# Cross-attention, then a top-two mixture-of-experts layer with two shared experts

A Trainium2 kernel in raw Bass, and a series of changes to it. Each change is traced through the code, then its result is given.

The kernel projects queries and keys, applies attention with a max-subtracted softmax, normalises, and scores each token against eight experts and a shared-expert gate. Tokens are scattered into `slots_dram` in a row region per expert, and a block table made on the vector engine drives loads of 23 blocks of 128 rows, handled as 12 pairs. The tensor engine transposes and multiplies, with weights and activations split into a high and a low part; the scalar engine evacuates PSUM and applies SiLU, the vector engine forms products and low parts, and GpSimd scatters rows in and results out. The shared experts run in two halves of 512 tokens and are added to `x1` by `base`, after which `finish` adds the two routed results. All eight PSUM banks are reused by several phases, and counted semaphores order the engines.

## The inputs

The reference program's inputs, by name, type and shape:

~~~text
x: float32 [4, 256, 256]
ctx_1024: float32 [4, 256, 128]
L0_xattn_Wq: float32 [128, 128]
L0_xattn_bq: float32 [128]
L0_xattn_Wk: float32 [128, 128]
L0_xattn_bk: float32 [128]
L0_ffn_gate_w: float32 [8, 256]
L0_ffn_w_gate: float32 [8, 128, 256]
L0_ffn_w_up: float32 [8, 128, 256]
L0_ffn_w_down: float32 [8, 256, 128]
L0_ffn_sh_gate: float32 [256, 256]
L0_ffn_sh_up: float32 [256, 256]
L0_ffn_sh_down: float32 [256, 256]
L0_ffn_se_gate_w: float32 [1, 256]
~~~

## The kernel

This version passes the check below. Parts that the changes do not touch are left out, as marked.

~~~python
from contextlib import ExitStack
import numpy as np
import concourse.bass as bass
from concourse import mybir
P = 128
B = 4
L = 256
D = 128
E = 8
LT = L // P
KT = L // P
NT = B * LT
HB = 2
N = HB * L
HALVES = B // HB
SH = 2
UNITS = E + SH
R = E + 2
WU = 3 * L
EPS = 1e-5
WARM = 7
STAGES = 5
EROWS = B * L + P
ROW = L + 8
BLOCKS = 2 * B * L // P + E - 1
PAIRS = (BLOCKS + 1) // 2
JB = 2 * PAIRS
NXG = 6
NY = 3
PLACES = 2 * B * L
RSQRT_SEED = float(0x5F1FFFF9)
RSQRT_STEPS = 9
RSQRT_A, RSQRT_B = 0.703952253, 2.38924456
# ... lines 34 to 38 left out
ALU = mybir.AluOpType
ACT = mybir.ActivationFunctionType
AX = mybir.AxisListType
def xattn_moe_kernel(nc, proj, x, router, ffn, slots_dram, routed_dram, out):
    with ExitStack() as ctx:
        def sb(name, shape, dt=F32):
            return ctx.enter_context(nc.sbuf_tensor(name, shape, dt))
        def sem(name):
            return ctx.enter_context(nc.semaphore(name))
        bank = [ctx.enter_context(nc.psum_tensor(f"bank{i}", [P, 512], F32)) for i in range(8)]
        proj_sb = sb("proj_sb", [P, 2 + 2 * D + B * L])
        x_sb = sb("x_sb", [P, NT, L])
        router_sb = sb("router_sb", [P, KT, R])
        router_parts = sb("router_parts", [P, KT, 2, R], F32R)
        ffn_sb = sb("ffn_sb", [P, STAGES, WU])
        ffn_hi = sb("ffn_hi", [P, UNITS, WU], F32R)
        ffn_lo = sb("ffn_lo", [P, UNITS, WU], F32R)
        ident = sb("ident", [P, P])
        zeros = sb("zeros", [P, ROW])
        warm = sb("warm", [P, N], BF16)
        iota8 = sb("iota8", [P, 2 * LT, E])
        before = sb("before", [P, P], BF16)
        ones = sb("ones", [P, P], BF16)
        ones8 = sb("ones8", [P, E])
        no_region = sb("no_region", [P, E], BF16)
        block_no = sb("block_no", [P, JB])
        block_row = sb("block_row", [P, JB])
        lane = sb("lane", [P, 1])
        qT = sb("qT", [P, B * L])
        kT = sb("kT", [P, B * L])
        stats = sb("stats", [P, NT, 6])
# ... lines 70 to 97 left out
        unread, unread_in = sb("unread", [P, 1]), sb("unread_in", [P, 1])
        picks = sb("picks", [P, NT, 2, E])
        tally = sb("tally", [P, B, LT + 1, E], BF16)
        sel = sb("sel", [P, LT, 2, E])
        slot = sb("slot", [P, NT, 2], I32)
        count = sb("count", [P, E + 1])
        pad_of = sb("pad_of", [P, E], I32)
        blocks_up = sb("blocks_up", [P, E], I32)
        blocks_of = sb("blocks_of", [P, E], I32)
        blocks_to = sb("blocks_to", [P, E])
        past = sb("past", [P, JB, E])
        row_step = sb("row_step", [P, E])
        row_terms = sb("row_terms", [P, JB, E])
        row_sum = sb("row_sum", [P, JB])
        row_of = sb("row_of", [P, JB], I32)
        expert_of = sb("expert_of", [P, JB], I32)
        left_step = sb("left_step", [P, E])
        left_terms = sb("left_terms", [P, JB, E])
# ... lines 116 to 135 left out
        router_split, ffn_hi_ready, ffn_split = sem("router_split"), sem("ffn_hi_ready"), sem("ffn_split")
        qk_ready, q_stored, k_stored = sem("qk_ready"), sem("q_stored"), sem("k_stored")
        xT_ready, xT_stored = sem("xT_ready"), sem("xT_stored")
        shift_ready, xr_ready = sem("shift_ready"), sem("xr_ready")
        energy_ready, nmax_ready, exp_ready = sem("energy_ready"), sem("nmax_ready"), sem("exp_ready")
        prob_ready, probT_ready, probT_stored = sem("prob_ready"), sem("probT_ready"), sem("probT_stored")
        xm_ready, x1_ready = sem("xm_ready"), sem("x1_ready")
        xn_ready, rows_ready = sem("xn_ready"), sem("rows_ready")
        xnT_ready, xnT_hi_ready, xnT_lo_ready = sem("xnT_ready"), sem("xnT_hi_ready"), sem("xnT_lo_ready")
        score_ready, margin_ready, tanh_ready = sem("score_ready"), sem("margin_ready"), sem("tanh_ready")
        score_read, prefix_read = sem("score_read"), sem("prefix_read")
        picked_ready, prefix_ready, slot_ready = sem("picked_ready"), sem("prefix_ready"), sem("slot_ready")
        pads_known, padded, zeros_ready = sem("pads_known"), sem("padded"), sem("zeros_ready")
        table_ready, scattered = sem("table_ready"), sem("scattered")
        sh_gate_ready, sh_up_ready = sem("sh_gate_ready"), sem("sh_up_ready")
        sh_silu_ready, sh_act_ready = sem("sh_silu_ready"), sem("sh_act_ready")
        sh_hi_ready, sh_lo_ready = sem("sh_hi_ready"), sem("sh_lo_ready")
        sh_out_ready, base_ready = sem("sh_out_ready"), sem("base_ready")
        xgT_ready, xg_hi_ready, xg_lo_ready = sem("xgT_ready"), sem("xg_hi_ready"), sem("xg_lo_ready")
        gu_ready, r_silu_ready, r_act_ready = sem("gu_ready"), sem("r_silu_ready"), sem("r_act_ready")
        actT_ready, r_hi_ready, r_lo_ready = sem("actT_ready"), sem("r_hi_ready"), sem("r_lo_ready")
        y_ready, y_stored, place_ready = sem("y_ready"), sem("y_stored"), sem("place_ready")
        y_sent = [sem(f"y_sent{i}") for i in range(NY)]
        out_ready, out_stored = sem("out_ready"), sem("out_stored")
# ... lines 160 to 168 left out
        CTX = [(0, L), (L, N), (N, B * L)]
        UNIT_ORDER = [E, E + 1] + list(range(E))
        SPLIT_AT = {u: i for i, u in enumerate(UNIT_ORDER)}
        Q_PS = [bank[0][:, 0:L], bank[1][:, 0:L], bank[2][:, :]]
        K_PS = [bank[0][:, L:N], bank[1][:, L:N], bank[3][:, :]]
        XT_BANK = [bank[6], bank[7], bank[0], bank[7]]
        E_BANK = [bank[4], bank[5], bank[1], bank[2]]
        PT_BANK = [bank[6], bank[3], bank[0], bank[7]]
        XM_BANK = [bank[4], bank[5], bank[1], bank[2]]
        XNT_BANK = [bank[6], bank[3], bank[0], bank[7]]
        SCORE_BANK, PREFIX_BANK = bank[4], bank[5]
        SH_GATE = [[bank[6], bank[1]], [bank[0], bank[1]]]
        SH_UP = [[bank[3], bank[2]], [bank[7], bank[2]]]
        SH_OUT = [[bank[6], bank[3]], [bank[0], bank[7]]]
        XG_BANK = [bank[6], bank[3]]
        GU_BANK = [bank[1], bank[2]]
        ACTT_BANK = [bank[4], bank[5]]
        Y_BANK = [bank[0], bank[7]]
        def tiles(ps):
            return ps[:, :].rearrange("p (t n) -> p t n", t=2)
        def scores_of(b):
            return SCORE_BANK[:, b * LT * 2 * R:(b + 1) * LT * 2 * R]
        def prefix_of(t0, t1):
            return PREFIX_BANK[:, t0 * E:t1 * E]
        def blocks_in(p):
            return min(2, BLOCKS - 2 * p)
        def blocks_before(p):
            return min(2 * p, BLOCKS)
        block = ctx.enter_context(nc.Block())
        @block.sync
        def _(sp):
            for i, (c0, c1) in enumerate(((0, C0 + L), (C0 + L, C0 + N), (C0 + N, C0 + B * L))):
                if i == 2:
                    sp.dma_start(router_sb[:], router).then_inc(router_in, 16)
                sp.dma_start(proj_sb[:, c0:c1], proj[:, c0:c1]).then_inc(proj_in[i], 16)
            for i, u in enumerate(UNIT_ORDER):
                if i >= STAGES:
                    sp.wait_ge(ffn_split, i - STAGES + 1)
                sp.dma_start(ffn_sb[:, i % STAGES, :], ffn[u]).then_inc(ffn_in[u], 16)
            sp.wait_ge(zeros_ready, 1)
            sp.dma_start(slots_dram[E * EROWS:(E + 1) * EROWS, :].rearrange("(k p) n -> p k n", p=P), zeros[:].rearrange(
                "p (o n) -> p o n", o=1).broadcast_to([P, EROWS // P, ROW])).then_inc(padded, 16)
            sp.wait_ge(pads_known, 1)
            for e in range(E):
                row = sp.value_load(pad_of[0:1, e:e + 1], min_val=e * EROWS, max_val=(e + 1) * EROWS - P)
                sp.dma_start(slots_dram[bass.ds(row, P), :], zeros[:]).then_inc(padded, 16)
            sp.wait_ge(table_ready, 1)
            sp.wait_ge(scattered, 16 * 2 * NT)
            sp.wait_ge(padded, 16 * (E + 1))
            for j in range(BLOCKS):
                if j >= NXG:
                    sp.wait_ge(xgT_ready, (j - NXG) // 2 + 1)
                    sp.wait_ge(place_ready, (j - NXG) // 2 + 1)
                row = sp.value_load(row_of[0:1, j:j + 1], min_val=0, max_val=(E + 1) * EROWS - P)
                sp.dma_start(xg[:, j % NXG, :], slots_dram[bass.ds(row, P), :]).then_inc(xg_in[j % NXG], 16)
            for i in range(NY):
                mine = [p for p in range(PAIRS) if p % NY == i]
                sp.wait_ge(y_sent[i], 16 * sum(blocks_in(p) for p in mine))
            for i in range(NT):
                sp.dma_start(back[:, i], routed_dram[i * 2 * P:(i + 1) * 2 * P, :].rearrange(
                    "(p a) n -> p a n", a=2)).then_inc(back_in[i], 16)
            for i in range(NT):
                sp.wait_ge(out_ready, i + 1)
                sp.dma_start(out[i], x1[:, i, :]).then_inc(out_stored, 16)
            sp.wait_ge(out_stored, 16 * NT)
        @block.gpsimd
        def _(pool):
            steps = [0]
            def then(ins):
                steps[0] += 1
                ins.then_inc(pool_step, 1)
                pool.wait_ge(pool_step, steps[0])
            def shift_x(b):
                pool.wait_ge(shift_ready, 1)
                for i in range(b * LT, (b + 1) * LT):
                    last = pool.tensor_scalar(xr[:, i, :], x_sb[:, i, :], shift[:, i:i + 1], None, ALU.subtract)
                last.then_inc(xr_ready, 1)
            def split_lo(i):
                u = UNIT_ORDER[i]
                pool.wait_ge(ffn_hi_ready, i + 1)
                pool.tensor_tensor(ffn_lo[:, u, :], ffn_sb[:, i % STAGES, :], ffn_hi[:, u, :].bitcast(F32),
                                   ALU.subtract).then_inc(ffn_split, 1)
            def send_rows(b):
                pool.wait_ge(slot_ready, b + 1)
                pool.wait_ge(rows_ready, b + 1)
                for i in range(b * LT, (b + 1) * LT):
                    for a in range(2):
                        pool.indirect_dma_start(
                            out=slots_dram[:, :], out_offset=bass.IndirectOffsetOnAxis(ap=slot[:, i, a:a + 1], axis=0),
                            in_=rows[:, i, a, :], in_offset=None).then_inc(scattered, 16)
            def send_y(j):
                p, k = j // 2, j % 2
                pool.wait_ge(y_stored, p + 1)
                pool.wait_ge(place_ready, p + 1)
                pool.indirect_dma_start(
                    out=routed_dram[:, :], out_offset=bass.IndirectOffsetOnAxis(ap=place[:, j:j + 1], axis=0),
                    in_=y_sb[:, p % NY, k, :], in_offset=None, bounds_check=PLACES - 1,
                    oob_is_err=False).then_inc(y_sent[p % NY], 16)
            pool.memset(zeros[:], 0.0).then_inc(zeros_ready, 1)
            pool.wait_ge(zeros_ready, 1)
            pool.affine_select(out=ident[:], in_=zeros[:, 0:P], compare_op=ALU.not_equal, fill=1.0, base=0,
                               pattern=[[-1, P]], channel_multiplier=1).then_inc(ident_ready, 1)
            pool.iota(iota8[:], pattern=[[0, 2 * LT], [1, E]], base=0, channel_multiplier=0,
                      allow_small_or_imprecise_dtypes=True)
            pool.affine_select(out=before[:], in_=zeros[:, 0:P], compare_op=ALU.is_ge, fill=1.0, base=0,
                               pattern=[[-1, P]], channel_multiplier=1)
            pool.iota(tally[:, 0, LT, :], pattern=[[EROWS // P, E]], base=0, channel_multiplier=0,
                      allow_small_or_imprecise_dtypes=True)
            pool.iota(no_region[:], pattern=[[-(EROWS // P), E]], base=0, channel_multiplier=0,
                      allow_small_or_imprecise_dtypes=True)
            pool.iota(block_no[:], pattern=[[1, JB]], base=0, channel_multiplier=0,
                      allow_small_or_imprecise_dtypes=True)
            pool.iota(block_row[:], pattern=[[P, JB]], base=0, channel_multiplier=0,
                      allow_small_or_imprecise_dtypes=True)
            pool.iota(lane[:], pattern=[[0, 1]], base=0, channel_multiplier=1,
                      allow_small_or_imprecise_dtypes=True)
            then(pool.memset(rows[:, :, :, L:ROW], 0.0))
            pool.iota(rows[:, :, :, L].bitcast(I32), pattern=[[2 * P, NT], [1, 2]], base=0,
                      channel_multiplier=2).then_inc(const_ready, 1)
            pool.wait_ge(router_in, 16)
            then(pool.tensor_copy(router_parts[:, :, 0], router_sb[:]))
            pool.tensor_tensor(router_parts[:, :, 1], router_sb[:], router_parts[:, :, 0].bitcast(F32),
# ... lines 291 to 308 left out
        def _(act):
            steps = [0]
            for b in range(B):
                tiles_b = slice(b * LT, (b + 1) * LT)
                act.dma_start(x_sb[:, tiles_b, :], x[tiles_b].rearrange("t p n -> p t n")).then_inc(x_in[b], 16)
            def store_qk(i):
                cols = slice(*CTX[i])
                act.wait_ge(qk_ready, 2 * i + 2)
                act.activation(qT[:, cols], Q_PS[i], ACT.Identity, bias=bq).then_inc(q_stored, 1)
                act.activation(kT[:, cols], K_PS[i], ACT.Identity, bias=bk).then_inc(k_stored, 1)
            def store_xT(b):
                act.wait_ge(xT_ready, b + 1)
                act.copy(xT[:, b], tiles(XT_BANK[b])).then_inc(xT_stored, 1)
            def load_table(func):
                act.activation(unread[:], unread_in[:], func)
            def exps(b):
                act.wait_ge(nmax_ready, b + 1)
                for t in range(LT):
                    i = b * LT + t
                    last = act.activation(pexp[:, b, t, :], tiles(E_BANK[b])[:, t, :], ACT.Exp,
                                          bias=nmax[:, i:i + 1], accum_out=psums[:, i:i + 1])
                last.then_inc(exp_ready, 1)
            def store_probT(b):
                act.wait_ge(probT_ready, b + 1)
                if b >= 2:
                    act.wait_ge(xm_ready, b - 1)
                act.copy(probT[:, b % 2], tiles(PT_BANK[b])).then_inc(probT_stored, 1)
            def split_hi(i):
                u = UNIT_ORDER[i]
                act.wait_ge(ffn_in[u], 16)
                act.copy(ffn_hi[:, u, :], ffn_sb[:, i % STAGES, :]).then_inc(ffn_hi_ready, 1)
            def second_rows(b):
                act.wait_ge(xn_ready, b + 1)
                act.wait_ge(const_ready, 1)
                last = act.copy(rows[:, b * LT:(b + 1) * LT, 1, 0:L], rows[:, b * LT:(b + 1) * LT, 0, 0:L])
                last.then_inc(rows_ready, 1)
            def store_xnT_hi(b):
                act.wait_ge(xnT_ready, b + 1)
                act.copy(xnT_hi[:, :, b * L:(b + 1) * L], tiles(XNT_BANK[b])).then_inc(xnT_hi_ready, 1)
            def routing_tanh(h):
                act.wait_ge(margin_ready, (h + 1) * HB)
                half = slice(h * HB * LT, (h + 1) * HB * LT)
                act.activation(tanh_sb[:, half], margin[:, half], ACT.Tanh, scale=0.5).then_inc(tanh_ready, 1)
            def shared_silu(h, u):
                act.wait_ge(sh_gate_ready, h * SH + u + 1)
                act.activation(sh_silu[:, u, :], SH_GATE[h][u][:, :], ACT.Silu).then_inc(sh_silu_ready, 1)
            def shared_hi(h, u):
                act.wait_ge(sh_act_ready, h * SH + u + 1)
                if h:
                    act.wait_ge(sh_out_ready, h)
                act.copy(sh_hi[:, u, :], sh_act[:, u, :]).then_inc(sh_hi_ready, 1)
            def gathered_hi(p):
                act.wait_ge(xgT_ready, p + 1)
                if p >= 2:
                    act.wait_ge(gu_ready, p - 1)
                n = blocks_in(p)
                act.copy(xg_hi[:, p % 2, :, 0:n, :], XG_BANK[p % 2][:, :].rearrange(
                    "p (k b n) -> p k b n", k=KT, b=2)[:, :, 0:n, :]).then_inc(xg_hi_ready, 1)
            def routed_silu(p):
                act.wait_ge(gu_ready, p + 1)
                if p >= 2:
                    act.wait_ge(r_act_ready, p - 1)
                n = blocks_in(p)
                act.activation(r_silu[:, p % 2, 0:n, :], tiles(GU_BANK[p % 2])[:, 0:n, 0:P],
                               ACT.Silu).then_inc(r_silu_ready, 1)
            def routed_hi(p):
                act.wait_ge(actT_ready, p + 1)
                if p >= 2:
                    act.wait_ge(y_ready, p - 1)
                n = blocks_in(p)
                act.copy(r_hi[:, p % 2, 0:n, :], ACTT_BANK[p % 2][:, 0:n * P].rearrange(
                    "p (b n) -> p b n", b=n)).then_inc(r_hi_ready, 1)
            def store_y(p):
                act.wait_ge(y_ready, p + 1)
                if p >= NY:
                    mine = [q for q in range(p) if q % NY == p % NY]
                    act.wait_ge(y_sent[p % NY], 16 * sum(blocks_in(q) for q in mine))
                n = blocks_in(p)
                act.copy(y_sb[:, p % NY, 0:n, :], tiles(Y_BANK[p % 2])[:, 0:n, :]).then_inc(y_stored, 1)
            act.wait_ge(warm_ready, 1)
            load_table(ACT.Exp)
# ... lines 390 to 402 left out
            exps(3)
            split_hi(1)
            store_probT(2)
            load_table(ACT.Silu)
            split_hi(2)
            store_xnT_hi(0)
            store_probT(3)
            store_xnT_hi(1)
            second_rows(0)
            second_rows(1)
            split_hi(3)
            split_hi(4)
            store_xnT_hi(2)
            second_rows(2)
            shared_silu(0, 0)
            store_xnT_hi(3)
            second_rows(3)
            shared_hi(0, 0)
            shared_silu(0, 1)
            shared_hi(0, 1)
            routing_tanh(0)
            for i in range(5, UNITS):
                split_hi(i)
            routing_tanh(1)
            gathered_hi(0)
            gathered_hi(1)
            for p in range(PAIRS):
                routed_silu(p)
                if p + 2 < PAIRS:
                    gathered_hi(p + 2)
                if p >= 1:
                    store_y(p - 1)
                routed_hi(p)
            store_y(PAIRS - 1)
            for u in range(SH):
                shared_silu(1, u)
            for u in range(SH):
                shared_hi(1, u)
        @block.vector
        def _(dve):
            steps = [0]
            def then(ins):
                steps[0] += 1
                ins.then_inc(dve_step, 1)
                dve.wait_ge(dve_step, steps[0])
            def rsqrt(m, y, i0, i1):
                n = slice(i0, i1)
                v, s, t = veps[:, n], seed[:, n], yy[:, n]
                then(dve.tensor_scalar(v, m[:, n, 1], EPS, None, ALU.add))
                then(dve.tensor_scalar(s, v.bitcast(I32), 1, None, ALU.logical_shift_right))
                then(dve.tensor_scalar(y[:, n].bitcast(I32), s, -1.0, RSQRT_SEED, ALU.mult, ALU.add))
                for a, c in ((-RSQRT_A, RSQRT_A * RSQRT_B), (-0.5, 1.5)):
# ... lines 455 to 466 left out
            def moments1(b):
                dve.wait_ge(x_in[b], 16)
                moments(x_sb, stats, mv, b)
            def row_max(b):
                dve.wait_ge(energy_ready, b + 1)
                dve.reduce_max(nmax[:, b * LT:(b + 1) * LT], tiles(E_BANK[b]), AX.X,
                               negate=True).then_inc(nmax_ready, 1)
# ... lines 474 to 480 left out
            def norm1():
                rsqrt(mv, rstd, 0, NT)
                dve.tensor_tensor(shift[:], mv[:, :, 0], rstd[:], ALU.mult).then_inc(shift_ready, 1)
# ... lines 484 to 491 left out
            def moments2(b):
                dve.wait_ge(x1_ready, b + 1)
                moments(x1, stats2, mv2, b)
# ... lines 495 to 528 left out
            def slots(b):
                both = slice(b * LT, (b + 1) * LT)
                dve.wait_ge(prefix_ready, b + 1)
                dve.tensor_tensor(sel[:], picks[:, both],
                                  prefix_of(b * LT, (b + 1) * LT).rearrange("p (t o e) -> p t o e", t=LT, o=1)
                                  .broadcast_to([P, LT, 2, E]), ALU.mult).then_inc(prefix_read, 1)
                dve.wait_ge(prefix_read, b + 1)
                with nc.allow_low_precision(reason="whole numbers"):
                    dve.tensor_reduce(slot[:, both], sel[:], AX.X, ALU.add).then_inc(slot_ready, 1)
            def of_expert(a):
                return a.rearrange("p (o e) -> p o e", o=1).broadcast_to([P, JB, E])
            def of_block(a):
                return a.rearrange("p (j o) -> p j o", o=1).broadcast_to([P, JB, E])
            def block_table():
                dve.tensor_copy(pad_of[:], prefix_of(NT + 1, NT + 2)).then_inc(pads_known, 1)
                dve.memset(count[:, E:E + 1], 0.0)
                dve.tensor_copy(count[:, 0:E], prefix_of(NT, NT + 1))
                then(dve.tensor_scalar(blocks_up[:], prefix_of(NT, NT + 1), float(P - 1), None, ALU.add))
                then(dve.tensor_scalar(blocks_of[:], blocks_up[:], 7, None, ALU.arith_shift_right))
                dve.tensor_scalar(row_step[:], blocks_of[:], -float(P), float(EROWS), ALU.mult, ALU.add)
                then(dve.tensor_tensor_scan(blocks_to[:], ones8[:], blocks_of[:], 0.0, ALU.mult, ALU.add))
                then(dve.tensor_tensor(past[:], of_expert(blocks_to[:]), of_block(block_no[:]), ALU.is_le))
                then(dve.tensor_tensor(row_terms[:], past[:], of_expert(row_step[:]), ALU.mult))
                with nc.allow_low_precision(reason="whole numbers"):
                    dve.tensor_reduce(expert_of[:], past[:], AX.X, ALU.add)
                then(dve.tensor_reduce(row_sum[:], row_terms[:], AX.X, ALU.add))
                dve.tensor_tensor(row_of[:], row_sum[:], block_row[:], ALU.add).then_inc(table_ready, 1)
            def block_ends():
                then(dve.tensor_tensor(left_step[:], count[:, 1:E + 1], count[:, 0:E], ALU.subtract))
                then(dve.scalar_tensor_tensor(left_step[:], blocks_of[:], float(P), left_step[:], ALU.mult, ALU.add))
                then(dve.tensor_tensor(left_terms[:], past[:], of_expert(left_step[:]), ALU.mult))
                then(dve.tensor_reduce(left[:], left_terms[:], AX.X, ALU.add))
                then(dve.scalar_tensor_tensor(left[:], left[:], count[:, 0:1], block_row[:], ALU.add, ALU.subtract))
                then(dve.tensor_scalar(valid[:], left[:], lane[:, 0:1], None, ALU.is_gt))
                then(dve.tensor_scalar(nowhere[:], valid[:], -float(PLACES), float(PLACES), ALU.mult, ALU.add))
            def shares(h):
                dve.wait_ge(tanh_ready, h + 1)
                half = slice(h * HB * LT, (h + 1) * HB * LT)
                dve.tensor_scalar(sgate[:, half], tanh_sb[:, half, 1], 0.5, 0.5, ALU.mult, ALU.add)
                dve.tensor_scalar(share0[:, half], tanh_sb[:, half, 0], 0.5, 0.5, ALU.mult, ALU.add)
                then(dve.tensor_scalar(share1[:, half], tanh_sb[:, half, 0], -0.5, 0.5, ALU.mult, ALU.add))
            def shared_act(h, u):
                dve.wait_ge(sh_silu_ready, h * SH + u + 1)
                dve.wait_ge(sh_up_ready, h * SH + u + 1)
                dve.tensor_tensor(sh_act[:, u, :], SH_UP[h][u][:, :], sh_silu[:, u, :],
                                  ALU.mult).then_inc(sh_act_ready, 1)
            def shared_lo(h, u):
                dve.wait_ge(sh_hi_ready, h * SH + u + 1)
                dve.tensor_tensor(sh_lo[:, u, :], sh_act[:, u, :], sh_hi[:, u, :].bitcast(F32),
                                  ALU.subtract).then_inc(sh_lo_ready, 1)
            def base(h):
                dve.wait_ge(sh_out_ready, h + 1)
                for t in range(HB * LT):
                    i = h * HB * LT + t
                    last = dve.scalar_tensor_tensor(x1[:, i, :], tiles(SH_OUT[h][t // 2])[:, t % 2, :],
                                                    sgate[:, i:i + 1], x1[:, i, :], ALU.mult, ALU.add)
                last.then_inc(base_ready, 1)
            def gathered_lo(p):
                dve.wait_ge(xg_hi_ready, p + 1)
                n = blocks_in(p)
                dve.tensor_tensor(xg_lo[:, p % 2, :, 0:n, :], XG_BANK[p % 2][:, :].rearrange(
                    "p (k b n) -> p k b n", k=KT, b=2)[:, :, 0:n, :], xg_hi[:, p % 2, :, 0:n, :].bitcast(F32),
                                  ALU.subtract).then_inc(xg_lo_ready, 1)
            def places(p):
                for j in range(2 * p, 2 * p + blocks_in(p)):
                    dve.wait_ge(xg_in[j % NXG], 16 * (j // NXG + 1))
                    last = dve.scalar_tensor_tensor(place[:, j:j + 1], xg[:, j % NXG, L:L + 1].bitcast(I32),
                                                    valid[:, j:j + 1], nowhere[:, j:j + 1], ALU.mult, ALU.add)
                last.then_inc(place_ready, 1)
            def routed_act(p):
# ... lines 599 to 602 left out
                dve.tensor_tensor(r_act[:, p % 2, 0:n, :], tiles(GU_BANK[p % 2])[:, 0:n, P:2 * P],
                                  r_silu[:, p % 2, 0:n, :], ALU.mult).then_inc(r_act_ready, 1)
            def routed_lo(p):
                dve.wait_ge(r_hi_ready, p + 1)
                n = blocks_in(p)
                dve.tensor_tensor(r_lo[:, p % 2, 0:n, :], ACTT_BANK[p % 2][:, 0:n * P].rearrange(
                    "p (b n) -> p b n", b=n), r_hi[:, p % 2, 0:n, :].bitcast(F32),
                                  ALU.subtract).then_inc(r_lo_ready, 1)
            def finish(i):
                dve.wait_ge(back_in[i], 16)
                then(dve.scalar_tensor_tensor(x1[:, i, :], back[:, i, 0, :], share0[:, i:i + 1], x1[:, i, :],
                                              ALU.mult, ALU.add))
                dve.scalar_tensor_tensor(x1[:, i, :], back[:, i, 1, :], share1[:, i:i + 1], x1[:, i, :],
                                         ALU.mult, ALU.add).then_inc(out_ready, 1)
# ... lines 617 to 660 left out
            slots(2)
            shared_act(0, 1)
            shared_lo(0, 1)
            top_two(3)
            slots(3)
            block_table()
            shares(0)
            base(0)
            block_ends()
            shares(1)
            gathered_lo(0)
            places(0)
            gathered_lo(1)
            places(1)
            for p in range(PAIRS):
                routed_act(p)
                if p + 2 < PAIRS:
                    gathered_lo(p + 2)
                    places(p + 2)
                routed_lo(p)
            for u in range(SH):
                shared_act(1, u)
            for i in range(LT):
                finish(i)
            for u in range(SH):
                shared_lo(1, u)
            for i in range(LT, HB * LT):
                finish(i)
            base(1)
            dve.wait_ge(base_ready, 2)
            for i in range(HB * LT, NT):
                finish(i)
        @block.tensor
        def _(pe):
            def transpose4(dst, src):
                for k in range(KT):
                    for t in range(LT):
                        last = pe.transpose(dst[:, k, t * P:(t + 1) * P], src[:, t, k * P:(k + 1) * P], ident[:])
                return last
            def project(i):
                c0, c1 = CTX[i]
                pe.wait_ge(proj_in[i], 16)
                pe.matmul(Q_PS[i], wqT, ctxT[:, c0:c1], start=True, stop=True).then_inc(qk_ready, 1)
                pe.matmul(K_PS[i], wkT, ctxT[:, c0:c1], start=True, stop=True).then_inc(qk_ready, 1)
            def transpose_x(b):
                pe.wait_ge(x_in[b], 16)
# ... lines 707 to 709 left out
            def energy(b):
                pe.wait_ge(q_stored, min(b, 2) + 1)
                pe.wait_ge(k_stored, min(b, 2) + 1)
                for t in range(LT):
# ... lines 714 to 717 left out
            def transpose_prob(b):
                pe.wait_ge(prob_ready, b + 1)
                pe.wait_ge(xT_stored, (1, 2, 3, 4)[b])
                transpose4(tiles(PT_BANK[b]), pexp[:, b]).then_inc(probT_ready, 1)
# ... lines 722 to 729 left out
            def warm_up(n):
                for _ in range(n):
                    pe.matmul(bank[3][:, :], warm[:, 0:P], warm[:], start=True, stop=True)
            def transpose_xn(b):
                pe.wait_ge(xn_ready, b + 1)
                pe.wait_ge(probT_stored, b + 1)
                transpose4(tiles(XNT_BANK[b]), rows[:, b * LT:(b + 1) * LT, 0, :]).then_inc(xnT_ready, 1)
            def route(b):
                pe.wait_ge(router_split, 1)
                pe.wait_ge(x1_ready, 1)
                pe.wait_ge(xnT_lo_ready, b + 1)
                if b:
                    pe.wait_ge(score_read, b)
                for t in range(LT):
                    cols = slice(b * L + t * P, b * L + (t + 1) * P)
                    parts = [(a, k) for k in range(KT) for a in (xnT_lo, xnT_hi)]
                    for i, (a, k) in enumerate(parts):
                        last = pe.matmul(scores_of(b)[:, t * 2 * R:(t + 1) * 2 * R], a[:, k, cols],
                                         router_parts[:, k].rearrange("p i r -> p (i r)"),
                                         start=(i == 0), stop=(i == len(parts) - 1))
                last.then_inc(score_ready, 1)
            def prefix(b):
                pe.wait_ge(const_ready, 1)
                pe.wait_ge(x1_ready, 2)
                pe.wait_ge(picked_ready, b + 1)
                if b:
                    pe.wait_ge(prefix_read, b)
                i0, i1, end = b * LT, b * LT + 1, (b + 1) * LT
                pe.matmul(prefix_of(i0, end), ones[:], tally[:, b, LT:, :].broadcast_to([P, LT, E]), start=True,
                          stop=False)
                pe.matmul(prefix_of(i1, end), ones[:], tally[:, b, 0, :], start=False, stop=False)
                last = pe.matmul(prefix_of(i0, end), before[:], tally[:, b, 0:LT, :], start=False, stop=True)
                if b == B - 1:
                    pe.matmul(prefix_of(NT, NT + 1), ones[:], no_region[:], start=True, stop=False)
                    for t in range(LT + 1):
                        pe.matmul(prefix_of(NT, NT + 1), ones[:], tally[:, b, t, :], start=False, stop=(t == LT))
                    for t in range(LT + 1):
                        last = pe.matmul(prefix_of(NT + 1, NT + 2), ones[:], tally[:, b, t, :], start=(t == 0),
                                         stop=(t == LT))
                last.then_inc(prefix_ready, 1)
            def shared_hidden(h, u, kind, ps):
                unit = E + u
                for i, (w, a, ready) in enumerate(((ffn_hi, xnT_hi, xnT_hi_ready), (ffn_lo, xnT_hi, xnT_hi_ready),
                                                   (ffn_hi, xnT_lo, xnT_lo_ready))):
                    pe.wait_ge(ready, (h + 1) * HB)
                    for k in range(KT):
                        c = k * L + kind * P
                        last = pe.matmul(ps[:, :], w[:, unit, c:c + P], a[:, k, h * N:(h + 1) * N],
                                         start=(i == 0 and k == 0), stop=(i == 2 and k == KT - 1))
                return last
            def shared_gate(h, u):
                pe.wait_ge(ffn_split, u + 1)
                if h == 0:
                    pe.wait_ge(x1_ready, 2 + u)
                else:
                    pe.wait_ge(r_act_ready, PAIRS)
                    pe.wait_ge(y_stored, PAIRS)
                shared_hidden(h, u, 0, SH_GATE[h][u]).then_inc(sh_gate_ready, 1)
            def shared_up(h, u):
                if h == 0:
                    pe.wait_ge(x1_ready, 3 + u)
                shared_hidden(h, u, 1, SH_UP[h][u]).then_inc(sh_up_ready, 1)
            def shared_down(h):
                pe.wait_ge(sh_lo_ready, (h + 1) * SH)
                for t in range(HB * LT):
                    for u in range(SH):
                        for a, w in ((sh_hi, ffn_hi), (sh_hi, ffn_lo), (sh_lo, ffn_hi)):
                            last = pe.matmul(tiles(SH_OUT[h][t // 2])[:, t % 2, :], a[:, u, t * P:(t + 1) * P],
                                             w[:, E + u, 2 * L:3 * L], start=(u == 0 and a is sh_hi and w is ffn_hi),
                                             stop=(u == SH - 1 and a is sh_lo))
                last.then_inc(sh_out_ready, 1)
            def gather_T(p):
                if p < 2:
                    pe.wait_ge(base_ready, 1)
                else:
                    pe.wait_ge(xg_lo_ready, p - 1)
                ps = XG_BANK[p % 2][:, :].rearrange("p (k b n) -> p k b n", k=KT, b=2)
                for b in range(blocks_in(p)):
                    j = 2 * p + b
                    pe.wait_ge(xg_in[j % NXG], 16 * (j // NXG + 1))
                    for k in range(KT):
                        last = pe.transpose(ps[:, k, b, :], xg[:, j % NXG, k * P:(k + 1) * P], ident[:])
                last.then_inc(xgT_ready, 1)
            chosen = [None] * JB
            def routed_hidden(p):
                if p < 2:
                    pe.wait_ge(sh_act_ready, 2)
                else:
                    pe.wait_ge(r_act_ready, p - 1)
                pe.wait_ge(xg_lo_ready, p + 1)
                for b in range(blocks_in(p)):
                    j = 2 * p + b
                    chosen[j] = pe.value_load(expert_of[0:1, j:j + 1], min_val=0, max_val=E)
                    u = bass.ds(chosen[j], 1)
                    for i, (w, a) in enumerate(((ffn_hi, xg_hi), (ffn_lo, xg_hi), (ffn_hi, xg_lo))):
                        for k in range(KT):
                            last = pe.matmul(tiles(GU_BANK[p % 2])[:, b, :], a[:, p % 2, k, b, :],
                                             w[:, u, k * L:(k + 1) * L].rearrange("p o n -> p (o n)"),
                                             start=(i == 0 and k == 0), stop=(i == 2 and k == KT - 1))
                last.then_inc(gu_ready, 1)
            def act_T(p):
                pe.wait_ge(r_act_ready, p + 1)
                if p < 2:
                    pe.wait_ge(table_ready, 1)
                else:
                    pe.wait_ge(r_lo_ready, p - 1)
                for b in range(blocks_in(p)):
                    last = pe.transpose(ACTT_BANK[p % 2][:, b * P:(b + 1) * P], r_act[:, p % 2, b, :], ident[:])
                last.then_inc(actT_ready, 1)
            def routed_down(p):
                if p < 2:
                    pe.wait_ge(base_ready, 1)
                else:
                    pe.wait_ge(y_stored, p - 1)
                pe.wait_ge(r_lo_ready, p + 1)
                for b in range(blocks_in(p)):
                    u = bass.ds(chosen[2 * p + b], 1)
                    for i, (a, w) in enumerate(((r_hi, ffn_hi), (r_hi, ffn_lo), (r_lo, ffn_hi))):
                        last = pe.matmul(tiles(Y_BANK[p % 2])[:, b, :], a[:, p % 2, b, :],
                                         w[:, u, 2 * L:3 * L].rearrange("p o n -> p (o n)"), start=(i == 0), stop=(i == 2))
                last.then_inc(y_ready, 1)
# ... lines 851 to 878 left out
            transpose_xn(2)
            shared_up(0, 0)
            prefix(1)
            route(2)
            shared_gate(0, 1)
            transpose_xn(3)
            prefix(2)
            shared_up(0, 1)
            route(3)
            shared_down(0)
            prefix(3)
            pe.wait_ge(table_ready, 1)
            pe.wait_ge(ffn_split, UNITS)
            gather_T(0)
            gather_T(1)
            for p in range(PAIRS):
                routed_hidden(p)
                if p + 2 < PAIRS:
                    gather_T(p + 2)
                if p >= 1:
                    routed_down(p - 1)
                act_T(p)
            routed_down(PAIRS - 1)
            for u in range(SH):
                shared_gate(1, u)
                shared_up(1, u)
            shared_down(1)
def kernel(x, ctx_1024, L0_xattn_Wq, L0_xattn_bq, L0_xattn_Wk, L0_xattn_bk, L0_ffn_gate_w, L0_ffn_w_gate,
           L0_ffn_w_up, L0_ffn_w_down, L0_ffn_sh_gate, L0_ffn_sh_up, L0_ffn_sh_down, L0_ffn_se_gate_w):
    import concourse.bacc as bacc
    from concourse.bass_utils import run_bass_kernel_spmd
    def rows(a):
        return np.asarray(a, dtype=np.float32)
    ctxT = rows(ctx_1024).reshape(B * L, D).T
    proj = np.concatenate([rows(L0_xattn_bq)[:, None], rows(L0_xattn_bk)[:, None], rows(L0_xattn_Wq).T,
                           rows(L0_xattn_Wk).T, ctxT], axis=1)
    router = np.concatenate([rows(L0_ffn_gate_w), rows(L0_ffn_se_gate_w), np.zeros((1, L), np.float32)], axis=0)
    router = router.T.reshape(KT, P, R).transpose(1, 0, 2)
    def hidden_blocks(experts, shared):
        w = np.concatenate([rows(experts), rows(shared).reshape(SH, P, L)], axis=0)
        return w.reshape(UNITS, P, KT, P).transpose(0, 3, 2, 1)
    gate = hidden_blocks(L0_ffn_w_gate, L0_ffn_sh_gate)
    up = hidden_blocks(L0_ffn_w_up, L0_ffn_sh_up)
    hidden = np.stack([gate, up], axis=3).reshape(UNITS, P, KT * 2 * P)
    down = np.concatenate([rows(L0_ffn_w_down), rows(L0_ffn_sh_down).reshape(L, SH, P).transpose(1, 0, 2)], axis=0)
    ffn = np.concatenate([hidden, down.transpose(0, 2, 1)], axis=2)
    nc = bacc.Bacc("TRN2", target_bir_lowering=False, num_devices=1)
    arrays = {"proj": proj, "x": rows(x).reshape(NT, P, L), "router": router, "ffn": ffn}
    arrays = {name: np.ascontiguousarray(a) for name, a in arrays.items()}
    args = [nc.dram_tensor(name, a.shape, F32, kind="ExternalInput").ap() for name, a in arrays.items()]
    out = nc.dram_tensor("out", (NT, P, L), F32, kind="ExternalOutput").ap()
    slots_dram = nc.dram_tensor("slots_dram", ((E + 1) * EROWS, ROW), F32, kind="Internal").ap()
    routed_dram = nc.dram_tensor("routed_dram", (PLACES, L), F32, kind="Internal").ap()
    xattn_moe_kernel(nc, *args, slots_dram, routed_dram, out)
    result = run_bass_kernel_spmd(nc, [arrays], core_ids=[0]).results[0]["out"]
    return np.ascontiguousarray(result.reshape(B, L, L))
~~~

## The check

Each version is built for the chip and then run in the instruction-level simulator with its race detector on. The run must end, and the outputs must be finite and agree with the reference within bounds. A version can fail by a data race (a PSUM bank conflict among them), a semaphore race, a deadlock, NaN or inf, wrong values, a read of memory that it has not written, or a refusal by the build. The simulator fills memory that was never written with NaN and refuses most reads of bytes that still belong to an earlier tile.

## Change 1, to the kernel above

~~~diff
--- before.py
+++ after.py
@@ -424,6 +424,10 @@
             for i in range(5, UNITS):
                 split_hi(i)
             routing_tanh(1)
+            for u in range(SH):
+                shared_silu(1, u)
+            for u in range(SH):
+                shared_hi(1, u)
             gathered_hi(0)
             gathered_hi(1)
             for p in range(PAIRS):
@@ -668,6 +672,11 @@
             base(0)
             block_ends()
             shares(1)
+            shared_act(1, 0)
+            shared_act(1, 1)
+            shared_lo(1, 0)
+            shared_lo(1, 1)
+            base(1)
             gathered_lo(0)
             places(0)
             gathered_lo(1)
@@ -678,17 +687,7 @@
                     gathered_lo(p + 2)
                     places(p + 2)
                 routed_lo(p)
-            for u in range(SH):
-                shared_act(1, u)
-            for i in range(LT):
-                finish(i)
-            for u in range(SH):
-                shared_lo(1, u)
-            for i in range(LT, HB * LT):
-                finish(i)
-            base(1)
-            dve.wait_ge(base_ready, 2)
-            for i in range(HB * LT, NT):
+            for i in range(NT):
                 finish(i)
         @block.tensor
         def _(pe):
@@ -781,9 +780,8 @@
                 pe.wait_ge(ffn_split, u + 1)
                 if h == 0:
                     pe.wait_ge(x1_ready, 2 + u)
-                else:
-                    pe.wait_ge(r_act_ready, PAIRS)
-                    pe.wait_ge(y_stored, PAIRS)
+                elif u == 1:
+                    pe.wait_ge(sh_act_ready, 2)
                 shared_hidden(h, u, 0, SH_GATE[h][u]).then_inc(sh_gate_ready, 1)
             def shared_up(h, u):
                 if h == 0:
@@ -813,7 +811,7 @@
             chosen = [None] * JB
             def routed_hidden(p):
                 if p < 2:
-                    pe.wait_ge(sh_act_ready, 2)
+                    pe.wait_ge(sh_act_ready, 4)
                 else:
                     pe.wait_ge(r_act_ready, p - 1)
                 pe.wait_ge(xg_lo_ready, p + 1)
@@ -838,7 +836,7 @@
                 last.then_inc(actT_ready, 1)
             def routed_down(p):
                 if p < 2:
-                    pe.wait_ge(base_ready, 1)
+                    pe.wait_ge(base_ready, 2)
                 else:
                     pe.wait_ge(y_stored, p - 1)
                 pe.wait_ge(r_lo_ready, p + 1)
@@ -887,6 +885,10 @@
             route(3)
             shared_down(0)
             prefix(3)
+            for u in range(SH):
+                shared_gate(1, u)
+                shared_up(1, u)
+            shared_down(1)
             pe.wait_ge(table_ready, 1)
             pe.wait_ge(ffn_split, UNITS)
             gather_T(0)
@@ -899,10 +901,6 @@
                     routed_down(p - 1)
                 act_T(p)
             routed_down(PAIRS - 1)
-            for u in range(SH):
-                shared_gate(1, u)
-                shared_up(1, u)
-            shared_down(1)
 def kernel(x, ctx_1024, L0_xattn_Wq, L0_xattn_bq, L0_xattn_Wk, L0_xattn_bk, L0_ffn_gate_w, L0_ffn_w_gate,
            L0_ffn_w_up, L0_ffn_w_down, L0_ffn_sh_gate, L0_ffn_sh_up, L0_ffn_sh_down, L0_ffn_se_gate_w):
     import concourse.bacc as bacc
~~~

The change moves the second half's shared-expert work ahead of the routed loop on three engines, keeps the old trailing scalar-engine calls, and adjusts waits. Two things are to be checked: whether the trailing `shared_silu(1, u)` and `shared_hi(1, u)` touch only banks and buffers no other engine still needs, and whether `SH_GATE`, `SH_UP` and `SH_OUT` banks are fully read before `routed_hidden` and `routed_down` write them.

`PAIRS` is 12, and the trailing calls stand after `store_y(PAIRS - 1)`, which waits for `y_ready` at 12. `routed_down(11)` gives that count with the tensor engine's last matmul, so no write to banks 0 and 1 follows. `routed_act` read bank 1 as well; `act_T(11)` waited for `r_act_ready` at 12, so all twelve reads lie behind the same count. `sh_silu` was last read by `shared_act(1, u)`, which the earlier `shared_hi(1, 1)` awaited through `sh_act_ready` at 4. `sh_hi` was last read by `shared_lo(1, u)` and `shared_down(1)`, both ahead of `routed_down(11)`. The repeated calls overwrite data nobody needs, and their waits are already met.

`SH_GATE[1]` is banks 0 and 1, `SH_UP[1]` banks 7 and 2, `SH_OUT[1]` banks 0 and 7. `shared_act(1, 1)` waits for `sh_silu_ready` at 4, so `sh_act_ready` at 4 covers every gate and up read. `routed_hidden` awaits it before banks 1 and 2. `base(1)` reads banks 0 and 7 and raises `base_ready` to 2, which `routed_down` awaits before writing them. That wait, carried on through `y_ready`, `y_sent` and `back_in`, also puts the `x1` writes of `base(1)` ahead of `finish`.

The moved matmuls find their banks free as well. Unit 0 overwrites banks 0 and 7 after `xnT_hi_ready` and `xnT_lo_ready` at 4, when the transposed tokens there have been read. Unit 1 overwrites banks 1 and 2 after `sh_act_ready` at 2, past the first half's reads. `shared_down(1)` overwrites banks 0 and 7 after `sh_lo_ready` at 4, past the reads of unit 0's products.

Verdict: it passes the check.

Result: the version passed the check.

## Change 2, on top of change 1

~~~diff
--- before.py
+++ after.py
@@ -313,8 +313,9 @@
                 act.dma_start(x_sb[:, tiles_b, :], x[tiles_b].rearrange("t p n -> p t n")).then_inc(x_in[b], 16)
             def store_qk(i):
                 cols = slice(*CTX[i])
+                act.wait_ge(qk_ready, 2 * i + 1)
+                act.activation(qT[:, cols], Q_PS[i], ACT.Identity, bias=bq).then_inc(q_stored, 1)
                 act.wait_ge(qk_ready, 2 * i + 2)
-                act.activation(qT[:, cols], Q_PS[i], ACT.Identity, bias=bq).then_inc(q_stored, 1)
                 act.activation(kT[:, cols], K_PS[i], ACT.Identity, bias=bk).then_inc(k_stored, 1)
             def store_xT(b):
                 act.wait_ge(xT_ready, b + 1)
@@ -406,21 +407,21 @@
             load_table(ACT.Silu)
             split_hi(2)
             store_xnT_hi(0)
+            store_xnT_hi(1)
             store_probT(3)
-            store_xnT_hi(1)
             second_rows(0)
             second_rows(1)
             split_hi(3)
             split_hi(4)
+            shared_silu(0, 0)
             store_xnT_hi(2)
+            routing_tanh(0)
             second_rows(2)
-            shared_silu(0, 0)
+            shared_hi(0, 0)
+            shared_silu(0, 1)
             store_xnT_hi(3)
             second_rows(3)
-            shared_hi(0, 0)
-            shared_silu(0, 1)
             shared_hi(0, 1)
-            routing_tanh(0)
             for i in range(5, UNITS):
                 split_hi(i)
             routing_tanh(1)
@@ -438,10 +439,6 @@
                     store_y(p - 1)
                 routed_hi(p)
             store_y(PAIRS - 1)
-            for u in range(SH):
-                shared_silu(1, u)
-            for u in range(SH):
-                shared_hi(1, u)
         @block.vector
         def _(dve):
             steps = [0]
~~~

The change gives each activation in `store_qk` its own `qk_ready` count, reorders several scalar-engine steps, and drops the trailing `shared_silu(1, u)` and `shared_hi(1, u)`. Two things are to be checked: whether `store_qk`'s read of `Q_PS[i]` is safe beside the matmul that writes `K_PS[i]`, and whether every wait in the reordered stream is met by work that needs no later scalar-engine instruction.

`Q_PS[0]` is `bank[0][:, 0:L]` and `K_PS[0]` is `bank[0][:, L:N]`, two halves of one bank on all 128 partitions. `project(0)` issues the matmul into `Q_PS[0]` and then the one into `K_PS[0]`; each adds 1 to `qk_ready`, and no wait stands between them. The new `act.wait_ge(qk_ready, 2 * i + 1)` asks for 1 at `i` = 0, which the first matmul alone gives. The scalar engine can then read bank 0 while the tensor engine writes its other half; the wait for 2 comes after that read.

The Trainium skill's page "PSUM — Partial Sum Buffer" states that such a pair collides even at disjoint columns and that the read can return wrong data. `store_qk(1)` repeats the fault on bank 1, while `i` = 2 uses banks 2 and 3.

The reordered steps lie later: `exps(3)` stands ahead of them and needs energies that await `q_stored`. Four `shared_silu` and four `shared_hi` calls remain, with one increment each, and 4 is the highest count awaited. The data race on bank 0 is met first.

Verdict: it fails with a data race.

Result: the version failed with a data race.

~~~text
PsumBankConflict: PSUM bank conflict (core 0): Activation READ(bank0) and the earlier PE WRITE(bank0) both use PSUM bank 0, partitions 0-31, and nothing orders them: the earlier instruction is PE instruction #9 and engine Activation is only synchronized with PE instructions through #8. Two engines may not access one 2048-byte PSUM bank within the same 32-partition quadrant at the same time, reads included and whether or not their bytes overlap (here partitions 0-127 on PE and 0-127 on Activation): the bank is one single-ported RAM per partition and the hardware does not arbitrate. On trn2 the NEFF runs to completion and NRT reports TRAINIUM_NC_ERROR_TYPE_PSUM_COLLISION (NRT_EXEC_COMPLETED_WITH_ERR, code 1004), a colliding read can return corrupted data and a colliding Activation or DVE write is mostly dropped; measured for every pairing of a PE write, an Activation read or write and a DVE read or write in one block, clean across quadrants and across banks. Order the two with a semaphore wait, or put them on different banks. (neuron-cc's scheduler fences such pairs, in a pass concourse does not run; Tile serializes the accesses to each PSUM bank.)
[cut]
~~~

## Change 3, on top of change 1

~~~diff
--- before.py
+++ after.py
@@ -438,10 +438,6 @@
                     store_y(p - 1)
                 routed_hi(p)
             store_y(PAIRS - 1)
-            for u in range(SH):
-                shared_silu(1, u)
-            for u in range(SH):
-                shared_hi(1, u)
         @block.vector
         def _(dve):
             steps = [0]
@@ -811,7 +807,7 @@
             chosen = [None] * JB
             def routed_hidden(p):
                 if p < 2:
-                    pe.wait_ge(sh_act_ready, 4)
+                    pe.wait_ge(sh_act_ready, 2)
                 else:
                     pe.wait_ge(r_act_ready, p - 1)
                 pe.wait_ge(xg_lo_ready, p + 1)
~~~

The change removes the trailing scalar-engine calls of `shared_silu(1, u)` and `shared_hi(1, u)` and lowers the `sh_act_ready` count in `routed_hidden` from 4 to 2. Two things are to be checked: whether `shared_silu(1, 1)` and `shared_act(1, 1)` have read their banks before `routed_hidden` writes `GU_BANK`, and whether every wait on `sh_silu_ready` and `sh_hi_ready` is met by the remaining calls.

Unit 1 of the second half has its gate product in bank 1 and its up product in bank 2, the two banks of `GU_BANK`. `shared_silu(1, 1)` reads bank 1 and raises `sh_silu_ready` to 4. `shared_act(1, 1)` waits for that 4, reads bank 2 and raises `sh_act_ready` to 4. `shared_hi(1, 1)` waits for this and raises `sh_hi_ready` to 4; `shared_lo(1, 1)` waits for that and raises `sh_lo_ready` to 4. `shared_down(1)` opens with `pe.wait_ge(sh_lo_ready, (h + 1) * SH)`, a count of 4, and stands ahead of `gather_T(0)` and `routed_hidden(0)` in the tensor engine's stream. Both reads are therefore finished before `GU_BANK` is first written, even though `routed_hidden` itself asks only for 2.

In the scalar stream one call of `shared_silu` and one of `shared_hi` remains for each half and unit, those of the second half between `routing_tanh(1)` and `gathered_hi(0)`. That makes four increments on each semaphore. The largest counts awaited are 4, by `shared_act(1, 1)` and `shared_lo(1, 1)`, so the dropped calls fed no wait.

Verdict: it passes the check.

Result: the version passed the check.

## Change 4, on top of change 3

~~~diff
--- before.py
+++ after.py
@@ -807,7 +807,7 @@
             chosen = [None] * JB
             def routed_hidden(p):
                 if p < 2:
-                    pe.wait_ge(sh_act_ready, 2)
+                    pe.wait_ge(sh_act_ready, 4)
                 else:
                     pe.wait_ge(r_act_ready, p - 1)
                 pe.wait_ge(xg_lo_ready, p + 1)
@@ -832,7 +832,7 @@
                 last.then_inc(actT_ready, 1)
             def routed_down(p):
                 if p < 2:
-                    pe.wait_ge(base_ready, 2)
+                    pe.wait_ge(base_ready, 1)
                 else:
                     pe.wait_ge(y_stored, p - 1)
                 pe.wait_ge(r_lo_ready, p + 1)
~~~

The change raises the `sh_act_ready` count that `routed_hidden` awaits for the first two pairs from 2 to 4 and lowers the `base_ready` count in `routed_down` from 2 to 1. Two things are to be checked: whether `base(1)` has read `SH_OUT[1]` before `routed_down` writes `Y_BANK`, and whether `sh_act_ready` reaches 4 without depending on `routed_hidden`.

`SH_OUT[1]` is banks 0 and 7, the two banks of `Y_BANK`. `base(1)` reads them on the vector engine ahead of `gathered_lo(0)`, and so ahead of `routed_lo(0)`. Besides `base_ready`, `routed_down(0)` has `pe.wait_ge(r_lo_ready, p + 1)`, a count of 1, which `routed_lo(0)` gives when it completes. The Trainium skill's page "PSUM — Partial Sum Buffer" states that the VectorE queue is strict FIFO, so that increment stands behind all four operations of `base(1)`. `routed_down(1)` asks for 2, later in the same queue. The reads are finished before `Y_BANK` is written, with `base_ready` asked only for 1. The same increment, carried on through `y_ready`, `y_sent` and `back_in`, also puts the `x1` writes of `base(1)` ahead of `finish`.

`sh_act_ready` gets its last two increments from `shared_act(1, 0)` and `shared_act(1, 1)`, which wait for `sh_silu_ready` and `sh_up_ready` at 3 and 4. `shared_gate(1, u)` and `shared_up(1, u)` stand right after `prefix(3)` in the tensor stream, and `shared_silu(1, u)` stands before `gathered_hi(0)` in the scalar stream. Unit 1's gate needs `sh_act_ready` at 2, from the first half. None of this work needs `routed_hidden`, so the count of 4 is reached.

Verdict: it passes the check.

Result: the version passed the check.
